# A change to a kernel

A Trainium2 kernel in Tile for eight cores. Each change is traced through the code before it is run; then its result is given, and at the end why.

## The reference

~~~python
import numpy as np
import jax
import jax.numpy as jnp
def _softmax(x, axis=-1):
    return jax.nn.softmax(x, axis=axis)
def _gelu(x):
    return jax.nn.gelu(x, approximate=True)
def _silu(x):
    return jax.nn.silu(x)
def _sigmoid(x):
    return jax.nn.sigmoid(x)
def _layernorm(x, axis=-1, eps=1e-05):
    m = jnp.mean(x, axis=axis, keepdims=True)
    v = jnp.var(x, axis=axis, keepdims=True)
    return (x - m) / jnp.sqrt(v + eps)
def _scatter_add(tgt, idx, src, axis=0):
    return tgt.at[idx].add(src)
def _segment_sum(src, seg, n):
    return jax.ops.segment_sum(src, seg, n)
kernel_name = 'mk_macaron_d1_jaxref_r8_6863ba'
def setup_float32(seed: int=0):
    np.random.seed(seed)
    _w = jnp.asarray
    def _L0_attn_setup():
        import jax, jax.numpy as jnp
        import numpy as np
        D_MODEL, H, DK, DV = (128, 16, 64, 64)
        key = jax.random.key(0)
        ks = jax.random.split(key, 9)
        s = lambda fan_in: 1.0 / np.sqrt(fan_in)
        return {'x': jax.random.normal(ks[0], (2, 256, D_MODEL), dtype=jnp.float32), 'Wq': jax.random.uniform(ks[1], (D_MODEL, H * DK), jnp.float32, -s(D_MODEL), s(D_MODEL)), 'bq': jax.random.uniform(ks[2], (H * DK,), jnp.float32, -s(D_MODEL), s(D_MODEL)), 'Wk': jax.random.uniform(ks[3], (D_MODEL, DK), jnp.float32, -s(D_MODEL), s(D_MODEL)), 'bk': jax.random.uniform(ks[4], (DK,), jnp.float32, -s(D_MODEL), s(D_MODEL)), 'Wv': jax.random.uniform(ks[5], (D_MODEL, DV), jnp.float32, -s(D_MODEL), s(D_MODEL)), 'bv': jax.random.uniform(ks[6], (DV,), jnp.float32, -s(D_MODEL), s(D_MODEL)), 'Wo': jax.random.uniform(ks[7], (H * DV, D_MODEL), jnp.float32, -s(H * DV), s(H * DV)), 'bo': jax.random.uniform(ks[8], (D_MODEL,), jnp.float32, -s(H * DV), s(H * DV))}
    _L0_attn_in = _L0_attn_setup()
    def _L0_ffn_setup():
        import jax, jax.numpy as jnp
        import numpy as np
        K = 2
        key = jax.random.key(0)
        ks = jax.random.split(key, 9)
        B, S, D, O, E = (4, 128, 128, 128, 8)
        sc = 0.02
        return {'x': jax.random.normal(ks[0], (B, S, D), dtype=jnp.float32), 'gate_w': jax.random.normal(ks[1], (D, E), dtype=jnp.float32) * sc, 'gate_b': jax.random.normal(ks[2], (E,), dtype=jnp.float32) * sc, 'w1': jax.random.normal(ks[3], (E, D, O), dtype=jnp.float32) * sc, 'b1': jax.random.normal(ks[4], (E, O), dtype=jnp.float32) * sc, 'w2': jax.random.normal(ks[5], (E, O, O), dtype=jnp.float32) * sc, 'b2': jax.random.normal(ks[6], (E, O), dtype=jnp.float32) * sc, 'w3': jax.random.normal(ks[7], (E, O, O), dtype=jnp.float32) * sc, 'b3': jax.random.normal(ks[8], (E, O), dtype=jnp.float32) * sc}
    _L0_ffn_in = _L0_ffn_setup()
    _d = {'L0_attn_x': _L0_attn_in['x'], 'L0_attn_Wq': _L0_attn_in['Wq'], 'L0_attn_bq': _L0_attn_in['bq'], 'L0_attn_Wk': _L0_attn_in['Wk'], 'L0_attn_bk': _L0_attn_in['bk'], 'L0_attn_Wv': _L0_attn_in['Wv'], 'L0_attn_bv': _L0_attn_in['bv'], 'L0_attn_Wo': _L0_attn_in['Wo'], 'L0_attn_bo': _L0_attn_in['bo'], 'L0_ffn_gate_w': _L0_ffn_in['gate_w'], 'L0_ffn_gate_b': _L0_ffn_in['gate_b'], 'L0_ffn_w1': _L0_ffn_in['w1'], 'L0_ffn_b1': _L0_ffn_in['b1'], 'L0_ffn_w2': _L0_ffn_in['w2'], 'L0_ffn_b2': _L0_ffn_in['b2'], 'L0_ffn_w3': _L0_ffn_in['w3'], 'L0_ffn_b3': _L0_ffn_in['b3']}
    _x0 = _d['L0_attn_x']
    _d['L0_attn_x'] = jax.random.normal(jax.random.fold_in(jax.random.key(0), 1), (8, 512, 128), dtype=_x0.dtype)
    del _x0
    return _d
def reference_float32(L0_attn_x, L0_attn_Wq, L0_attn_bq, L0_attn_Wk, L0_attn_bk, L0_attn_Wv, L0_attn_bv, L0_attn_Wo, L0_attn_bo, L0_ffn_gate_w, L0_ffn_gate_b, L0_ffn_w1, L0_ffn_b1, L0_ffn_w2, L0_ffn_b2, L0_ffn_w3, L0_ffn_b3):
    def _L0_attn_ref(x, Wq, bq, Wk, bk, Wv, bv, Wo, bo):
        import jax, jax.numpy as jnp
        import numpy as np
        D_MODEL, H, DK, DV = (128, 16, 64, 64)
        B, S, _ = x.shape
        q = (x @ Wq + bq).reshape(B, S, H, DK)
        k = x @ Wk + bk
        v = x @ Wv + bv
        scores = jnp.einsum('bshd,btd->bhst', q, k) / np.sqrt(DK).astype(x.dtype)
        w = jax.nn.softmax(scores, axis=-1)
        out = jnp.einsum('bhst,btd->bshd', w, v).reshape(B, S, H * DV)
        return out @ Wo + bo
    def _L0_ffn_ref(x, gate_w, gate_b, w1, b1, w2, b2, w3, b3):
        import jax, jax.numpy as jnp
        import numpy as np
        K = 2
        E = gate_w.shape[-1]
        logits = jnp.einsum('bsd,de->bse', x, gate_w) + gate_b
        probs = jax.nn.softmax(logits, axis=1)
        vals, idx = jax.lax.top_k(probs, K)
        h = jax.nn.relu(jnp.einsum('bsd,edo->ebso', x, w1) + b1[:, None, None, :])
        h = jax.nn.relu(jnp.einsum('ebso,eop->ebsp', h, w2) + b2[:, None, None, :])
        y = jax.nn.relu(jnp.einsum('ebso,eop->ebsp', h, w3) + b3[:, None, None, :])
        onehot = jax.nn.one_hot(idx, E, dtype=x.dtype)
        w_tok = jnp.einsum('bske,bsk->bse', onehot, vals)
        ind = onehot.max(axis=2)
        v = jnp.einsum('ebso,bse->eo', y, w_tok)
        out = jnp.einsum('bse,eo->bso', ind, v)
        return out
    x = L0_attn_x
    x = x + 0.5 * _L0_ffn_ref(_layernorm(x, axis=-1), L0_ffn_gate_w, L0_ffn_gate_b, L0_ffn_w1, L0_ffn_b1, L0_ffn_w2, L0_ffn_b2, L0_ffn_w3, L0_ffn_b3)
    x = x + _L0_attn_ref(_layernorm(x, axis=-1), L0_attn_Wq, L0_attn_bq, L0_attn_Wk, L0_attn_bk, L0_attn_Wv, L0_attn_bv, L0_attn_Wo, L0_attn_bo)
    x = x + 0.5 * _L0_ffn_ref(_layernorm(x, axis=-1), L0_ffn_gate_w, L0_ffn_gate_b, L0_ffn_w1, L0_ffn_b1, L0_ffn_w2, L0_ffn_b2, L0_ffn_w3, L0_ffn_b3)
    return x
_drawn_inputs = setup_float32
def setup_float32(seed=0):
    import zlib
    import numpy as np
    out = dict(_drawn_inputs(seed))
    spreads = {}
    factors = {'L0_attn_Wq': 4.941,
     'L0_attn_bq': 8.0,
     'L0_attn_Wk': 5.005,
     'L0_attn_bk': 64.0,
     'L0_attn_Wv': 2.986,
     'L0_attn_bo': 9.178,
     'L0_ffn_gate_b': 64.0,
     'L0_ffn_w1': 8.0,
     'L0_ffn_b1': 8.0,
     'L0_ffn_w2': 8.0,
     'L0_ffn_b2': 8.0,
     'L0_ffn_w3': 4.378,
     'L0_attn_bv': 4.343}
    for name, (base, spread) in spreads.items():
        noise = np.random.default_rng([zlib.crc32(name.encode()), seed]).standard_normal(out[name].shape)
        drawn = base * np.exp(spread * noise) if base else spread * noise
        out[name] = jnp.asarray(drawn.astype(out[name].dtype))
    for name, factor in factors.items():
        out[name] = (out[name] * factor).astype(out[name].dtype)
    return out
def setup_inputs():
    return {k: jnp.asarray(v).astype(jnp.bfloat16) for k, v in setup_float32(0).items()}
def reference(**inputs):
    out = reference_float32(**{k: v.astype(jnp.float32) for k, v in inputs.items()})
    return jax.tree.map(lambda v: v.astype(jnp.bfloat16), out)
~~~

## The kernel

This version passes the check below. Lines that stand in the diff are not repeated here, as marked.

~~~python
from concourse import mybir
ACT = mybir.ActivationFunctionType
ALU = mybir.AluOpType
AX = mybir.AxisListType
ENG = mybir.EngineType
F32 = mybir.dt.float32
BF = mybir.dt.bfloat16
F16 = mybir.dt.float16
ALL = [list(range(8))]
def input_shard_spec():
    return {"L0_attn_x": (("core_a", "core_b", "hbm"), None, None)}
def kernel(tc, ins, outs):
    nc = tc.nc
# ... lines 14 to 223 stand in the diff
                for u in range(4):
                    pr = g * 4 + u
                    nc.tensor.matmul(qp[:, u, :], wq[:, pr * 128:(pr + 1) * 128], xaT[:, j * 128:(j + 1) * 128], start=True, stop=True)
                qT = rot.tile([128, 4, 128], F16, name="qT")
                nc.vector.tensor_tensor(qT[:], qp[:], biasT[:, 16 + g * 4:20 + g * 4].unsqueeze(2).to_broadcast([128, 4, 128]), ALU.add)
                qTs[i] = qT
            def scores(i, c):
                if c == 0:
                    wts[i] = rot.tile([128, 4, 2, 4, 128], BF, name="wt_att")
                sc = psc.tile([128, 2, 512], F32, name="sc")
                for ab in range(2):
# ... lines 235 to 247 stand in the diff
                av = avs[i, ab]
                rc = rot.tile([128, 4], F32, name="rc")
                nc.vector.reciprocal(rc[:], av[:, :, 64])
                nc.vector.tensor_tensor(ons[i][:, :, ab, :], av[:, :, 0:64], rc[:].unsqueeze(2).to_broadcast([128, 4, 64]), ALU.mult)
            def otr(i):
                ot = pm.tile([128, 4, 128], F16, name="m")
                for u in range(4):
                    nc.tensor.transpose(ot[:, u, :], ons[i][:, u].rearrange("p a d -> p (a d)"), id16[:])
                oT = rot.tile([128, 4, 128], F16, name="oT")
                nc.vector.tensor_copy(oT[:], ot[:])
# ... lines 258 to 335 stand in the diff
~~~

## The check

Each version is built for the chip and then run in the instruction-level simulator with its race detector on. The run must end, and the outputs must be finite and agree with the reference within bounds. A version can fail by a data race, a semaphore race, a deadlock, NaN or inf, wrong values, a read of memory that it has not written, or a refusal by the build. The simulator fills memory that was never written with NaN and refuses most reads of bytes that still belong to an earlier tile. Tile gives a tile its slot at its first write; tiles of one tag take their slots in the order in which the code first writes them, while other ready work may be reordered; a deadlock over slots is found when the kernel is built. The race detector takes semaphore waits and drains, with what follows from them, as order. Queue order serves between TensorE's matmuls and transposes, except in the row-tile case below; on another engine it does not order a compute instruction's write after an earlier compute instruction's read, whatever the distance. It also counts as data races, when nothing orders them, two engines on one PSUM bank and 32-partition quadrant, reads included; two matmuls from different row tiles of one tiling mode into one bank and quadrant; and two Pool instructions in which different Q7 cores both read or both write the same 16 partitions, the cores being counted from each operand's start partition. A wait on an engine's compute instruction covers its earlier compute instructions. Most reads of SBUF or PSUM bytes last written under another tensor's name are refused, padding included.

## Change 1, to the kernel above

~~~diff
--- before.py
+++ after.py
@@ -14,210 +14,265 @@
     out = outs[0]
     I = ins
     with tc.sbuf_pool(name="const", bufs=1) as cst, tc.sbuf_pool(name="work", bufs=1) as wk, tc.sbuf_pool(name="rot", bufs=2) as rot:
+        ve = {n: cst.tile([128, 128], BF, name=f"ve{n}") for n in "ac"}
+        xall = cst.tile([128, 8, 512], BF, name="xall")
+        iall = cst.tile([128, 8, 512], BF, name="iall")
         nc.scalar.preload_act_table_set("natural_log_exp_and_others")
-        x = cst.tile([128, 4, 128], BF, name="x")
-        nc.sync.dma_start(x[:], I["L0_attn_x"].rearrange("b (p j) d -> p (b j) d", j=4))
-        rows = cst.tile([32, 128], BF, name="rows")
-        nc.gpsimd.dma_start(rows[0:8, :], I["L0_ffn_b1"][:, :])
-        nc.gpsimd.dma_start(rows[8:16, :], I["L0_ffn_b2"][:, :])
-        nc.gpsimd.dma_start(rows[16:24, :], I["L0_attn_bq"].rearrange("(r c) -> r c", c=128))
-        w1 = cst.tile([128, 8, 128], BF, name="w1")
-        w2 = cst.tile([128, 8, 128], BF, name="w2")
-        w3 = cst.tile([128, 8, 128], BF, name="w3")
-        gw = cst.tile([128, 8], BF, name="gw")
-        nc.sync.dma_start(w1[:], I["L0_ffn_w1"].rearrange("e d o -> d e o"))
-        nc.sync.dma_start(gw[:], I["L0_ffn_gate_w"][:, :])
-        nc.sync.dma_start(w2[:], I["L0_ffn_w2"].rearrange("e d o -> d e o"))
-        nc.sync.dma_start(w3[:], I["L0_ffn_w3"].rearrange("e d o -> d e o"))
-        nb3 = cst.tile([128, 8, 128], BF, name="nb3")
-        nc.gpsimd.dma_start(nb3[:].rearrange("p e o -> p (e o)"), I["L0_ffn_b3"].rearrange("(a e) o -> a (e o)", a=1).to_broadcast([128, 1024]))
-        b3r = cst.tile([8, 128], BF, name="b3r")
-        nc.gpsimd.dma_start(b3r[:], I["L0_ffn_b3"][:, :])
-        bv = cst.tile([1, 64], BF, name="bv")
-        nc.gpsimd.dma_start(bv[:], I["L0_attn_bv"].rearrange("(a e) -> a e", a=1))
-        bo = cst.tile([1, 128], BF, name="bo")
-        nc.gpsimd.dma_start(bo[:], I["L0_attn_bo"].rearrange("(a e) -> a e", a=1))
-        wk2 = cst.tile([128, 2, 64], BF, name="wk2")
-        nc.sync.dma_start(wk2[:, 0, :], I["L0_attn_Wk"][:, :])
-        wv = cst.tile([128, 64], BF, name="wv")
-        nc.sync.dma_start(wv[:], I["L0_attn_Wv"][:, :])
-        wq = cst.tile([128, 1024], BF, name="wq")
-        nc.sync.dma_start(wq[:], I["L0_attn_Wq"][:, :])
-        wo = cst.tile([128, 8, 128], BF, name="wo")
-        nc.sync.dma_start(wo[:], I["L0_attn_Wo"].rearrange("(c p) o -> p c o", p=128))
-        warm = cst.tile([128, 512], BF, name="warm")
-        nc.vector.memset(warm[:], 0.0)
-        id32 = cst.tile([128, 128], F32, name="id32")
-        nc.gpsimd.memset(id32[:], 1.0)
-        nc.gpsimd.affine_select(out=id32[:], in_=id32[:], compare_op=ALU.is_equal, fill=0.0, base=0, pattern=[[-1, 128]], channel_multiplier=1)
-        id16 = cst.tile([128, 128], F16, name="id16")
-        nc.vector.tensor_copy(id16[:], id32[:])
-        idb = cst.tile([128, 128], BF, name="idb")
-        nc.vector.tensor_copy(idb[:], id32[:])
-        ones = cst.tile([1, 128], BF, name="ones")
-        nc.vector.memset(ones[:], 1.0)
-        onec = cst.tile([128, 1], BF, name="onec")
-        nc.vector.memset(onec[:], 1.0)
-        eps = cst.tile([128, 1], F32, name="eps")
-        nc.vector.memset(eps[:], 1e-5)
-        mask8 = cst.tile([128, 8, 8], BF, name="mask8")
-        nc.gpsimd.memset(mask8[:], 1.0)
-        nc.gpsimd.affine_select(out=mask8[:], in_=mask8[:], compare_op=ALU.is_equal, fill=0.0, base=0, pattern=[[1, 8], [-1, 8]], channel_multiplier=0)
-        nc.gpsimd.tensor_scalar(nb3[:], nb3[:], -1.0, None, ALU.mult)
-        nc.gpsimd.tensor_copy(wk2[:, 1, :], wk2[:, 0, :])
-        biasT = cst.tile([128, 24], F32, name="biasT")
-        def stats(src, st, mv, j):
-            nc.vector.bn_stats(st[:, j, :], src)
-            nc.vector.bn_aggr(mv[:, j, :], st[:, j, :])
-        def rstd_of(rstd, mv, js):
-            nc.scalar.activation(rstd[:, js], mv[:, js, 1], ACT.Ln, bias=eps[:])
-            nc.scalar.activation(rstd[:, js], rstd[:, js], ACT.Exp, scale=-0.5)
-        def ln_tiles(nm):
-            return (wk.tile([128, 4, 6], F32, name=f"st{nm}"), wk.tile([128, 4, 2], F32, name=f"mv{nm}"), wk.tile([128, 4], F32, name=f"rstd{nm}"))
-        def ffn(src, mv, rstd, nm, mid=None):
-            with tc.psum_pool(name=f"pa{nm}", bufs=1) as pa, tc.psum_pool(name=f"pb{nm}", bufs=4) as pb:
-                xn = wk.tile([128, 4, 128], F32, name="xn")
-                hi = wk.tile([128, 4, 128], F16, name="hi")
-                lo = wk.tile([128, 4, 128], F16, name="lo")
-                hT = wk.tile([128, 512], F16, name="hT")
-                lT = wk.tile([128, 512], F16, name="lT")
-                tp = pa.tile([128, 512], F16, name="tp")
-                for j in range(4):
-                    nc.vector.tensor_scalar(hi[:, j, :], src[:, j, :], mv[:, j, 0:1], rstd[:, j:j + 1], ALU.subtract, ALU.mult)
-                    nc.tensor.transpose(tp[:, j * 128:(j + 1) * 128], hi[:, j, :], id16[:])
-                nc.vector.tensor_copy(hT[:], tp[:])
-                for j in range(4):
-                    nc.gpsimd.tensor_scalar(xn[:, j, :], src[:, j, :], mv[:, j, 0:1], rstd[:, j:j + 1], ALU.subtract, ALU.mult)
-                nc.gpsimd.tensor_tensor(lo[:], xn[:], hi[:], ALU.subtract)
-                if mid is not None:
-                    mid()
-                h1 = wk.tile([128, 8, 512], BF, name="h1")
-                h2 = wk.tile([128, 8, 512], BF, name="h2")
-                y = wk.tile([128, 8, 512], BF, name="y")
-                wm = wk.tile([128, 4, 8, 8], BF, name="wm")
-                iT = wk.tile([64, 512], BF, name="iT")
-                ws = wk.tile([8, 1], F32, name="ws")
-                vp = pa.tile([8, 128], F32, name="vp")
-                def layer12(e, layer, eng):
-                    ps = pb.tile([128, 512], F32, name="ps")
-                    w, s_, dst = (w1, None, h1) if layer == 0 else (w2, h1, h2)
-                    nc.tensor.matmul(ps[:], w[:, e, :], hT[:] if layer == 0 else s_[:, e, :], start=True, stop=True)
-                    b = biasT[:, layer * 8 + e:layer * 8 + e + 1]
-                    if eng == "a":
-                        nc.scalar.activation(dst[:, e, :], ps[:], ACT.Relu, bias=b)
-                    else:
-                        nc.vector.tensor_scalar(dst[:, e, :], ps[:], b, 0.0, ALU.add, ALU.max)
-                def layer3(e):
-                    ps = pb.tile([128, 4, 128], F32, name="ps")
-                    for j in range(4):
-                        nc.tensor.matmul(ps[:, j, :], h2[:, e, j * 128:(j + 1) * 128], w3[:, e, :], start=True, stop=True)
-                    nc.vector.tensor_tensor(y[:, e, :].rearrange("p (j o) -> p j o", j=4), ps[:], nb3[:, e, :].unsqueeze(1).to_broadcast([128, 4, 128]), ALU.max)
-                def vmm(e):
-                    for j in range(4):
-                        nc.tensor.matmul(vp[:], wm[:, j, e, :], y[:, e, j * 128:(j + 1) * 128], start=(j == 0 and e == 0), stop=(j == 3 and e == 7))
-                def gate():
-                    tp2 = pa.tile([128, 512], F16, name="tp")
-                    for j in range(4):
-                        nc.tensor.transpose(tp2[:, j * 128:(j + 1) * 128], lo[:, j, :], id16[:])
-                    nc.vector.tensor_copy(lT[:], tp2[:])
-                    lg = pa.tile([8, 512], F32, name="lg")
-                    nc.tensor.matmul(lg[:], gw[:], hT[:], start=True, stop=False)
-                    nc.tensor.matmul(lg[:], gw[:], lT[:], start=False, stop=True)
-                    nmx = wk.tile([8, 1], F32, name="nmx")
-                    nc.vector.tensor_reduce(nmx[:], lg[:], axis=AX.X, op=ALU.max, negate=True)
-                    ex = wk.tile([8, 512], F32, name="ex")
-                    sm = wk.tile([8, 1], F32, name="sm")
-                    nc.scalar.activation(ex[:], lg[:], ACT.Exp, bias=nmx[:], accum_out=sm[:])
-                    rs = wk.tile([8, 1], F32, name="rs")
-                    nc.vector.reciprocal(rs[:], sm[:])
-                    dg = wk.tile([8, 8], F32, name="dg")
-                    nc.vector.tensor_scalar(dg[:], id32[0:8, 0:8], rs[:], None, ALU.mult)
-                    pt = pa.tile([128, 4, 8], F32, name="lg")
-                    for j in range(4):
-                        nc.tensor.matmul(pt[:, j, :], ex[:, j * 128:(j + 1) * 128], dg[:], start=True, stop=True)
-                    t8 = wk.tile([128, 4, 8], F32, name="t8")
-                    for j in range(4):
-                        nc.vector.max(t8[:, j, :], pt[:, j, :])
-                    ind = wk.tile([128, 4, 8], BF, name="ind")
-                    nc.vector.tensor_tensor(ind[:], pt[:], t8[:, :, 1:2].to_broadcast([128, 4, 8]), ALU.is_ge)
-                    wh = wk.tile([128, 4, 8], BF, name="wh")
-                    nc.vector.scalar_tensor_tensor(wh[:], pt[:], 0.5, ind[:], ALU.mult, ALU.mult)
-                    for j in range(4):
-                        nc.gpsimd.tensor_tensor(wm[:, j], mask8[:], wh[:, j, :].unsqueeze(2).to_broadcast([128, 8, 8]), ALU.mult)
-                    indr = wk.tile([128, 4, 8, 8], BF, name="indr")
-                    for j in range(4):
-                        nc.gpsimd.tensor_copy(indr[:, j], ind[:, j, :].unsqueeze(1).to_broadcast([128, 8, 8]))
-                    ip = pa.tile([64, 512], BF, name="tp")
-                    for j in range(4):
-                        nc.tensor.transpose(ip[:, j * 128:(j + 1) * 128], indr[:, j].rearrange("p a b -> p (a b)"), idb[:])
-                    nc.vector.tensor_copy(iT[:], ip[:])
-                    wsp = pa.tile([8, 1], F32, name="lg")
-                    for j in range(4):
-                        nc.tensor.matmul(wsp[:], wh[:, j, :], onec[:], start=j == 0, stop=j == 3)
-                    nc.vector.tensor_copy(ws[:], wsp[:])
-                for i in range(8 + 5):
-                    if i < 8:
-                        layer12(i, 0, "a" if i not in (0, 1) else "v")
-                    if i == 2:
-                        gate()
-                    if 0 <= i - 1 < 8:
-                        layer12(i - 1, 1, "a" if i - 1 != 7 else "v")
-                    if 0 <= i - 2 < 8:
-                        layer3(i - 2)
-                    if 0 <= i - 5 < 8:
-                        vmm(i - 5)
-                vf = wk.tile([8, 128], F32, name="vf")
-                vm = wk.tile([8, 2, 128], BF, name="vm")
-                nc.vector.scalar_tensor_tensor(vf[:], b3r[:], ws[:], vp[:], ALU.mult, ALU.add)
-                nc.vector.tensor_copy(vm[:, 0, :], vf[:])
-                nc.vector.tensor_tensor(vm[:, 1, :], vf[:], vm[:, 0, :], ALU.subtract)
-                ve = wk.tile([64, 2, 128], BF, name=f"ve{nm}")
-                with tc.collective(replica_groups=ALL, shared_outs=[ve[:]], sems=1) as cc:
-                    (recv,) = cc.sems
-                    inc = cc.remote_dma_broadcast_einops(ve[:], vm[:], remote_sem=recv, repeat="R p h f -> S (R p) h f")
-                    cc.wait_inc(recv, inc, acquire=[ve[:]])
-            return iT, ve
-        with tc.psum_pool(name="pz", bufs=1) as pz:
-            wps = pz.tile([128, 512], F32, name="wps")
-            for i in range(8):
-                nc.tensor.matmul(wps[:], warm[:, 0:128], warm[:], start=True, stop=True)
-            bt = pz.tile([128, 24], BF, name="bt")
-            nc.tensor.transpose(bt[:], rows[0:24, :], idb[0:24, 0:24])
-            nc.vector.tensor_copy(biasT[:], bt[:])
-        sta, mva, rstda = ln_tiles("a")
+        with tc.collective(replica_groups=ALL, shared_outs=[ve["a"][:], ve["c"][:], xall[:], iall[:]], sems=4) as cc, \
+                tc.manual_schedule(engines={ENG.PE, ENG.Activation, ENG.DVE, ENG.Pool}):
+            body(tc, nc, I, out, cst, wk, rot, cc, ve, xall, iall)
+def body(tc, nc, I, out, cst, wk, rot, cc, ve, xall, iall):
+    sem = dict(zip("acxi", cc.sems))
+    x = cst.tile([128, 4, 128], BF, name="x")
+    nc.sync.dma_start(x[:], I["L0_attn_x"].rearrange("b (p j) d -> p (b j) d", j=4))
+    rows = cst.tile([32, 128], BF, name="rows")
+    w1 = cst.tile([128, 8, 128], BF, name="w1")
+    w2 = cst.tile([128, 8, 128], BF, name="w2")
+    w3 = cst.tile([128, 8, 128], BF, name="w3")
+    gw = cst.tile([128, 8], BF, name="gw")
+    nb3 = cst.tile([128, 8, 128], BF, name="nb3")
+    b3r = cst.tile([8, 128], BF, name="b3r")
+    bvp = cst.tile([128, 64], BF, name="bvp")
+    bop = cst.tile([128, 128], BF, name="bop")
+    wk2 = cst.tile([128, 2, 64], BF, name="wk2")
+    wv = cst.tile([128, 64], BF, name="wv")
+    wq = cst.tile([128, 1024], BF, name="wq")
+    wo = cst.tile([128, 8, 128], BF, name="wo")
+    nc.sync.dma_start(rows[0:8, :], I["L0_ffn_b1"][:, :])
+    nc.sync.dma_start(rows[8:16, :], I["L0_ffn_b2"][:, :])
+    nc.sync.dma_start(w1[:], I["L0_ffn_w1"].rearrange("e d o -> d e o"))
+    nc.sync.dma_start(rows[16:24, :], I["L0_attn_bq"].rearrange("(r c) -> r c", c=128))
+    nc.sync.dma_start(w2[:], I["L0_ffn_w2"].rearrange("e d o -> d e o"))
+    nc.sync.dma_start(w3[:], I["L0_ffn_w3"].rearrange("e d o -> d e o"))
+    nc.sync.dma_start(nb3[:].rearrange("p e o -> p (e o)"), I["L0_ffn_b3"].rearrange("(a e) o -> a (e o)", a=1).to_broadcast([128, 1024]))
+    nc.sync.dma_start(gw[:], I["L0_ffn_gate_w"][:, :])
+    nc.sync.dma_start(b3r[:], I["L0_ffn_b3"][:, :])
+    nc.sync.dma_start(wk2[:, 0, :], I["L0_attn_Wk"][:, :])
+    nc.sync.dma_start(wk2[:, 1, :], I["L0_attn_Wk"][:, :])
+    nc.sync.dma_start(wv[:], I["L0_attn_Wv"][:, :])
+    nc.sync.dma_start(wq[:], I["L0_attn_Wq"][:, :])
+    nc.sync.dma_start(wo[:], I["L0_attn_Wo"].rearrange("(c p) o -> p c o", p=128))
+    warm = cst.tile([128, 512], BF, name="warm")
+    nc.vector.memset(warm[:], 0.0)
+    eps = cst.tile([128, 1], F32, name="eps")
+    nc.vector.memset(eps[:], 1e-5)
+    onec = cst.tile([128, 1], BF, name="onec")
+    nc.vector.memset(onec[:], 1.0)
+    id32 = cst.tile([128, 128], F32, name="id32")
+    nc.gpsimd.memset(id32[:], 1.0)
+    nc.gpsimd.affine_select(out=id32[:], in_=id32[:], compare_op=ALU.is_equal, fill=0.0, base=0, pattern=[[-1, 128]], channel_multiplier=1)
+    mask8 = cst.tile([128, 8, 8], BF, name="mask8")
+    nc.gpsimd.memset(mask8[:], 1.0)
+    nc.gpsimd.affine_select(out=mask8[:], in_=mask8[:], compare_op=ALU.is_equal, fill=0.0, base=0, pattern=[[1, 8], [-1, 8]], channel_multiplier=0)
+    row0 = cst.tile([128, 128], BF, name="row0")
+    nc.gpsimd.memset(row0[:], 0.0)
+    nc.gpsimd.memset(row0[0:1, :], 1.0)
+    nc.gpsimd.memset(bvp[:], 0.0)
+    nc.gpsimd.memset(bop[:], 0.0)
+    nc.sync.dma_start(bvp[0:1, :], I["L0_attn_bv"].rearrange("(a e) -> a e", a=1))
+    nc.sync.dma_start(bop[0:1, :], I["L0_attn_bo"].rearrange("(a e) -> a e", a=1))
+    id16 = cst.tile([128, 128], F16, name="id16")
+    nc.vector.tensor_copy(id16[:], id32[:])
+    idb = cst.tile([128, 128], BF, name="idb")
+    nc.vector.tensor_copy(idb[:], id32[:])
+    kT = wk.tile([128, 512], F16, name="kT")
+    va = wk.tile([128, 4, 65], F16, name="va")
+    nc.vector.memset(va[:, :, 64:65], 1.0)
+    biasT = cst.tile([128, 24], F32, name="biasT")
+    class LN:
+        def __init__(s, nm):
+            s.st = wk.tile([128, 4, 6], F32, name=f"st{nm}")
+            s.mv = wk.tile([128, 4, 2], F32, name=f"mv{nm}")
+            s.rs = wk.tile([128, 4], F32, name=f"rstd{nm}")
+            s.nm = wk.tile([128, 4], F32, name=f"nmean{nm}")
+        def stats(s, src, j):
+            nc.vector.bn_stats(s.st[:, j, :], src)
+            nc.vector.bn_aggr(s.mv[:, j, :], s.st[:, j, :])
+        def rstd(s, lo, hi):
+            js = slice(lo, hi)
+            nc.scalar.activation(s.rs[:, js], s.mv[:, js, 1], ACT.Ln, bias=eps[:])
+            nc.scalar.activation(s.rs[:, js], s.rs[:, js], ACT.Exp, scale=-0.5)
+        def negm(s, lo, hi):
+            nc.vector.tensor_scalar(s.nm[:, lo:hi], s.mv[:, lo:hi, 0], -1.0, None, ALU.mult)
+        def norm(s, dst, src, j):
+            nc.vector.tensor_scalar(dst, src, s.mv[:, j, 0:1], s.rs[:, j:j + 1], ALU.subtract, ALU.mult)
+        def norm_pool(s, dst, src, j):
+            nc.gpsimd.tensor_scalar(dst, src, s.nm[:, j:j + 1], s.rs[:, j:j + 1], ALU.add, ALU.mult)
+    xn = wk.tile([128, 4, 128], F32, name="xn")
+    hi = wk.tile([128, 4, 128], F16, name="hi")
+    lo = wk.tile([128, 4, 128], F16, name="lo")
+    hT = wk.tile([128, 512], F16, name="hT")
+    lT = wk.tile([128, 512], F16, name="lT")
+    h1 = wk.tile([128, 8, 512], BF, name="h1")
+    h2 = wk.tile([128, 8, 512], BF, name="h2")
+    y = wk.tile([128, 8, 512], BF, name="y")
+    iTs = {n: wk.tile([128, 512], BF, name=f"iT{n}") for n in "ac"}
+    def ffn(nm, pa, pb):
+        iT = iTs[nm]
+        wm = wk.tile([128, 4, 8, 8], BF, name="wm")
+        vp = pa.tile([8, 128], F32, name="vp")
+        G = {}
+        def layer12(e, layer, eng):
+            ps = pb.tile([128, 512], F32, name="ps")
+            w, s_, dst = (w1, None, h1) if layer == 0 else (w2, h1, h2)
+            nc.tensor.matmul(ps[:], w[:, e, :], hT[:] if layer == 0 else s_[:, e, :], start=True, stop=True)
+            b = biasT[:, layer * 8 + e:layer * 8 + e + 1]
+            if eng == "a":
+                nc.scalar.activation(dst[:, e, :], ps[:], ACT.Relu, bias=b)
+            else:
+                nc.vector.tensor_scalar(dst[:, e, :], ps[:], b, 0.0, ALU.add, ALU.max)
+        def layer3(e):
+            ps = pb.tile([128, 4, 128], F32, name="ps")
+            for j in range(4):
+                nc.tensor.matmul(ps[:, j, :], h2[:, e, j * 128:(j + 1) * 128], w3[:, e, :], start=True, stop=True)
+            nc.vector.tensor_tensor(y[:, e, :].rearrange("p (j o) -> p j o", j=4), ps[:], nb3[:, e, :].unsqueeze(1).to_broadcast([128, 4, 128]), ALU.max)
+        def vmm(e):
+            for j in range(4):
+                nc.tensor.matmul(vp[:], wm[:, j, e, :], y[:, e, j * 128:(j + 1) * 128], start=(j == 0 and e == 0), stop=(j == 3 and e == 7))
+        def gate1():
+            nc.gpsimd.tensor_tensor(lo[:], xn[:], hi[:], ALU.subtract)
+        def gate2():
+            tp2 = pa.tile([128, 512], F16, name="tp")
+            for j in range(4):
+                nc.tensor.transpose(tp2[:, j * 128:(j + 1) * 128], lo[:, j, :], id16[:])
+            nc.vector.tensor_copy(lT[:], tp2[:])
+        def gate3():
+            lg = pa.tile([8, 512], F32, name="lg")
+            nc.tensor.matmul(lg[:], gw[:], hT[:], start=True, stop=False)
+            nc.tensor.matmul(lg[:], gw[:], lT[:], start=False, stop=True)
+            nmx = wk.tile([8, 1], F32, name="nmx")
+            nc.vector.tensor_reduce(nmx[:], lg[:], axis=AX.X, op=ALU.max, negate=True)
+            ex = wk.tile([8, 512], F32, name="ex")
+            sm = wk.tile([8, 1], F32, name="sm")
+            nc.scalar.activation(ex[:], lg[:], ACT.Exp, bias=nmx[:], accum_out=sm[:])
+            G["ex"], G["sm"] = ex, sm
+        def gate4():
+            rs = wk.tile([8, 1], F32, name="rs")
+            nc.vector.reciprocal(rs[:], G["sm"][:])
+            dg = wk.tile([8, 8], F32, name="dg")
+            nc.vector.tensor_scalar(dg[:], id32[0:8, 0:8], rs[:], None, ALU.mult)
+            pt = pa.tile([128, 4, 8], F32, name="lg")
+            for j in range(4):
+                nc.tensor.matmul(pt[:, j, :], G["ex"][:, j * 128:(j + 1) * 128], dg[:], start=True, stop=True)
+            t8 = wk.tile([128, 4, 8], F32, name="t8")
+            for j in range(4):
+                nc.vector.max(t8[:, j, :], pt[:, j, :])
+            ind = wk.tile([128, 4, 8], BF, name="ind")
+            nc.vector.tensor_tensor(ind[:], pt[:], t8[:, :, 1:2].to_broadcast([128, 4, 8]), ALU.is_ge)
+            wh = wk.tile([128, 4, 8], BF, name="wh")
+            nc.vector.scalar_tensor_tensor(wh[:], pt[:], 0.5, ind[:], ALU.mult, ALU.mult)
+            for j in range(4):
+                nc.gpsimd.tensor_tensor(wm[:, j], mask8[:], wh[:, j, :].unsqueeze(2).to_broadcast([128, 8, 8]), ALU.mult)
+            indr = wk.tile([128, 4, 16, 8], BF, name="indr")
+            for j in range(4):
+                nc.gpsimd.tensor_copy(indr[:, j], ind[:, j, :].unsqueeze(1).to_broadcast([128, 16, 8]))
+            G["indr"], G["wh"] = indr, wh
+        def gate5():
+            ip = pa.tile([128, 512], BF, name="tp")
+            for j in range(4):
+                nc.tensor.transpose(ip[:, j * 128:(j + 1) * 128], G["indr"][:, j].rearrange("p a b -> p (a b)"), idb[:])
+            nc.vector.tensor_copy(iT[:], ip[:])
+            if nm == "c":
+                cc.remote_dma_broadcast_einops(iall[:], iT[:], remote_sem=sem["i"], repeat="R p f -> S p R f")
+        def wsum():
+            wsp = pa.tile([8, 1], F32, name="lg")
+            for j in range(4):
+                nc.tensor.matmul(wsp[:], G["wh"][:, j, :], onec[:], start=j == 0, stop=j == 3)
+            ws = wk.tile([8, 1], F32, name="ws")
+            nc.vector.tensor_copy(ws[:], wsp[:])
+            G["ws"] = ws
+        gate1()
+        for i in range(10):
+            if i < 8:
+                layer12(i, 0, "a" if i not in (1, 3) else "v")
+            if i == 5:
+                gate3()
+            if 0 <= i - 1 < 8:
+                layer12(i - 1, 1, "a")
+            if 0 <= i - 2 < 8:
+                layer3(i - 2)
+            if i == 4:
+                gate2()
+            if i == 6:
+                gate4()
+            if i == 8:
+                wsum()
+            if i == 9:
+                for e in range(6):
+                    vmm(e)
+                gate5()
+        vmm(6)
+        vmm(7)
+        ws = G["ws"]
+        vf = wk.tile([8, 128], F32, name="vf")
+        vh = wk.tile([8, 128], BF, name=f"vh{nm}")
+        vl = wk.tile([8, 128], BF, name=f"vl{nm}")
+        pat = "R p f -> S (R p) f"
+        nc.vector.scalar_tensor_tensor(vh[:], b3r[:], ws[:], vp[:], ALU.mult, ALU.add)
+        i1 = cc.remote_dma_broadcast_einops(ve[nm][0:64, :], vh[:], remote_sem=sem[nm], repeat=pat)
+        nc.vector.scalar_tensor_tensor(vf[:], b3r[:], ws[:], vp[:], ALU.mult, ALU.add)
+        nc.vector.tensor_tensor(vl[:], vf[:], vh[:], ALU.subtract)
+        i2 = cc.remote_dma_broadcast_einops(ve[nm][64:128, :], vl[:], remote_sem=sem[nm], repeat=pat)
+        return i1 + i2
+    def dummies(t, k, n=512):
+        for _ in range(k):
+            nc.tensor.matmul(t[:, 0:n], warm[:, 0:128], warm[:, 0:n], start=True, stop=True)
+    with tc.psum_pool(name="pa1", bufs=1, reuse_waits="tile") as pa, tc.psum_pool(name="pb1", bufs=4, reuse_waits="tile") as pb:
+        wps = pa.tile([128, 512], F32, name="wps")
+        dummies(wps, 6)
+        bt = pa.tile([128, 24], BF, name="lg")
+        L = LN("a")
+        L.stats(x[:, 0, :], 0)
+        L.stats(x[:, 1, :], 1)
+        L.rstd(0, 2)
+        L.stats(x[:, 2, :], 2)
+        L.stats(x[:, 3, :], 3)
+        L.rstd(2, 4)
+        L.negm(0, 4)
+        tp = pa.tile([128, 512], F16, name="tp")
         for j in range(4):
-            stats(x[:, j, :], sta, mva, j)
-        rstd_of(rstda, mva, slice(0, 4))
-        iT, ve = ffn(x, mva, rstda, "a")
-        x1 = cst.tile([128, 4, 128], F32, name="x1")
-        x2 = cst.tile([128, 4, 128], F32, name="x2")
-        xaT = wk.tile([128, 512], F16, name="xaT")
-        stb, mvb, rstdb = ln_tiles("b")
-        with tc.psum_pool(name="px", bufs=1) as px:
-            xp = px.tile([128, 4, 128], F32, name="xp")
-            nc.tensor.matmul(xp[:].rearrange("p a b -> p (a b)"), idb[:], x[:].rearrange("p a b -> p (a b)"), start=True, stop=True)
-            for j in range(4):
-                for h in range(2):
-                    nc.tensor.matmul(xp[:, j, :], iT[:, j * 128:(j + 1) * 128], ve[:, h, :], start=False, stop=True, skip_group_check=True)
-            for j in range(4):
-                stats(xp[:, j, :], stb, mvb, j)
-            rstd_of(rstdb, mvb, slice(0, 4))
+            L.norm(hi[:, j, :], x[:, j, :], j)
+            L.norm_pool(xn[:, j, :], x[:, j, :], j)
+            nc.tensor.transpose(tp[:, j * 128:(j + 1) * 128], hi[:, j, :], id16[:])
+            if j == 1:
+                nc.scalar.copy(hT[:, 0:256], tp[:, 0:256])
+        nc.tensor.transpose(bt[:], rows[0:24, :], idb[0:24, 0:24])
+        nc.vector.tensor_copy(hT[:, 256:512], tp[:, 256:512])
+        nc.vector.tensor_copy(biasT[:], bt[:])
+        dummies(wps, 2)
+        nc.vector.tensor_scalar(nb3[:], nb3[:], -1.0, None, ALU.mult)
+        inc_a = ffn("a", pa, pb)
+        dummies(wps, 8)
+    with tc.psum_pool(name="px", bufs=1, reuse_waits="tile") as px:
+        acc = px.tile([128, 4, 128], F32, name="acc")
+        accf = acc[:].rearrange("p a b -> p (a b)")
+        nc.tensor.matmul(accf, idb[:], x[:].rearrange("p a b -> p (a b)"), start=True, stop=True)
+        cc.wait_inc(sem["a"], inc_a, acquire=[ve["a"][:]])
+        LC = LN("c")
+        x2 = wk.tile([128, 4, 128], F32, name="x2")
+        with tc.psum_pool(name="psc", bufs=2, reuse_waits="tile") as psc, tc.psum_pool(name="pav", bufs=2, reuse_waits="tile") as pav, \
+                tc.psum_pool(name="pm", bufs=1, reuse_waits="tile") as pm:
+            for j in range(4):
+                nc.tensor.matmul(acc[:, j, :], iTs["a"][:, j * 128:(j + 1) * 128], ve["a"][:], start=False, stop=True, skip_group_check=True)
+            L = LN("b")
             xa = wk.tile([128, 4, 128], F16, name="xa")
-            tp = px.tile([128, 512], F16, name="tpx")
-            for j in range(4):
-                nc.vector.tensor_scalar(xa[:, j, :], xp[:, j, :], mvb[:, j, 0:1], rstdb[:, j:j + 1], ALU.subtract, ALU.mult)
-                nc.tensor.transpose(tp[:, j * 128:(j + 1) * 128], xa[:, j, :], id16[:])
-            nc.vector.tensor_copy(xaT[:], tp[:])
-            nc.scalar.copy(x1[:], xp[:])
-        kT = wk.tile([128, 512], F16, name="kT")
-        va = wk.tile([128, 4, 65], F16, name="va")
-        nc.vector.memset(va[:, :, 64:65], 1.0)
-        stc, mvc, rstdc = ln_tiles("c")
-        with tc.psum_pool(name="psc", bufs=2) as psc, tc.psum_pool(name="pav", bufs=2) as pav, tc.psum_pool(name="pm", bufs=1) as pm, \
-                tc.manual_schedule(engines={ENG.PE, ENG.Activation, ENG.DVE}):
+            xaT = wk.tile([128, 512], F16, name="xaT")
+            L.stats(acc[:, 0, :], 0)
+            L.stats(acc[:, 1, :], 1)
+            L.rstd(0, 2)
+            L.stats(acc[:, 2, :], 2)
+            L.stats(acc[:, 3, :], 3)
+            L.rstd(2, 4)
+            dm = psc.tile([128, 2, 512], F32, name="sc")
+            dummies(dm[:, 0, :], 4)
+            tpa = pav.tile([128, 512], F16, name="av")
+            for j in range(4):
+                L.norm(xa[:, j, :], acc[:, j, :], j)
+                nc.tensor.transpose(tpa[:, j * 128:(j + 1) * 128], xa[:, j, :], id16[:])
+                if j == 1:
+                    nc.scalar.copy(xaT[:, 0:256], tpa[:, 0:256])
             steps = [(j, g) for j in range(4) for g in range(2)]
             qTs, wts, avs, ons, oTs = {}, {}, {}, {}, {}
-            acc = pm.tile([128, 4, 128], F32, name="acc")
             def qproj(i):
                 j, g = steps[i]
                 qp = pm.tile([128, 4, 128], F32, name="m")
@@ -235,13 +290,18 @@
                     pr_ = slice(ab * 64, ab * 64 + 64)
                     nc.tensor.matmul(sc[:, ab, :], kT[pr_, c * 128:(c + 1) * 128], qTs[i][pr_].rearrange("p a b -> p (a b)"), start=True, stop=True)
                 nc.scalar.activation(wts[i][:, c].rearrange("p a h s -> p (a h s)"), sc[:].rearrange("p a s -> p (a s)"), ACT.Exp, scale=0.125)
-            def av_mm(i, ab, us):
-                if us[0] == 0:
+            def av_mm(i, ab, cs=(0, 1, 2, 3)):
+                if cs[0] == 0:
                     avs[i, ab] = pav.tile([128, 4, 65], F32, name="av")
                 av = avs[i, ab]
-                for u in us:
-                    for c in range(4):
-                        nc.tensor.matmul(av[:, u, :], wts[i][:, c, ab, u, :], va[:, c, :], start=c == 0, stop=c == 3)
+                if len(cs) == 4:
+                    for u in range(4):
+                        for c in range(4):
+                            nc.tensor.matmul(av[:, u, :], wts[i][:, c, ab, u, :], va[:, c, :], start=c == 0, stop=c == 3)
+                else:
+                    for c in cs:
+                        for u in range(4):
+                            nc.tensor.matmul(av[:, u, :], wts[i][:, c, ab, u, :], va[:, c, :], start=c == 0 and u == 0, stop=True, skip_group_check=True)
             def norm(i, ab):
                 if ab == 0:
                     ons[i] = rot.tile([128, 4, 2, 64], F16, name="on")
@@ -258,78 +318,97 @@
                 oTs[i] = oT
             def womm(i):
                 j, g = steps[i]
-                if g == 0:
-                    nc.tensor.matmul(acc[:, j, :], ones[:], bo[:], start=True, stop=False)
                 for u in range(4):
-                    nc.tensor.matmul(acc[:, j, :], oTs[i][:, u, :], wo[:, g * 4 + u, :], start=False, stop=(g == 1 and u == 3))
+                    nc.tensor.matmul(acc[:, j, :], oTs[i][:, u, :], wo[:, g * 4 + u, :], start=False, stop=True, skip_group_check=True)
                 if g == 1:
-                    nc.vector.tensor_tensor(x2[:, j, :], acc[:, j, :], x1[:, j, :], ALU.add)
-                    stats(x2[:, j, :], stc, mvc, j)
+                    LC.stats(acc[:, j, :], j)
             kp = pav.tile([128, 512], F32, name="av")
-            nc.tensor.matmul(kp[:], wk2[:].rearrange("p a b -> p (a b)"), xaT[:], start=True, stop=True)
-            nc.scalar.copy(kT[:], kp[:])
+            wk2f = wk2[:].rearrange("p a b -> p (a b)")
+            nc.tensor.matmul(kp[:, 0:256], wk2f, xaT[:, 0:256], start=True, stop=True)
+            nc.scalar.copy(kT[:, 0:256], kp[:, 0:256])
             qproj(0)
+            nc.vector.tensor_copy(xaT[:, 256:512], tpa[:, 256:512])
+            nc.tensor.matmul(kp[:, 256:512], wk2f, xaT[:, 256:512], start=True, stop=True)
+            scores(0, 0)
+            nc.vector.tensor_copy(kT[:, 256:512], kp[:, 256:512])
+            nc.tensor.matmul(accf, row0[:], bop[:].unsqueeze(1).to_broadcast([128, 4, 128]), start=False, stop=True, skip_group_check=True)
             vps = pav.tile([128, 4, 64], F32, name="av")
+            nc.tensor.matmul(vps[:], row0[:], bvp[:].unsqueeze(1).to_broadcast([128, 4, 64]), start=True, stop=True)
             for c in range(4):
-                nc.tensor.matmul(vps[:, c, :], ones[:], bv[:], start=True, stop=False)
-                nc.tensor.matmul(vps[:, c, :], xaT[:, c * 128:(c + 1) * 128], wv[:], start=False, stop=True)
+                nc.tensor.matmul(vps[:, c, :], xaT[:, c * 128:(c + 1) * 128], wv[:], start=False, stop=True, skip_group_check=True)
             nc.vector.tensor_copy(va[:, :, 0:64], vps[:])
             n = len(steps)
-            for i in range(n + 1):
-                if i < n:
+            for i in range(n):
+                if i > 0:
                     scores(i, 0)
                 if i >= 2:
                     otr(i - 2)
                 if i >= 1:
-                    av_mm(i - 1, 0, (0, 1, 2, 3))
+                    av_mm(i - 1, 0)
                     norm(i - 1, 0)
-                if i < n:
-                    scores(i, 1)
+                scores(i, 1)
                 if i >= 2:
                     womm(i - 2)
                 if i + 1 < n:
                     qproj(i + 1)
-                if i < n:
-                    scores(i, 2)
+                scores(i, 2)
                 if i >= 1:
-                    av_mm(i - 1, 1, (0, 1, 2, 3))
+                    av_mm(i - 1, 1)
                     norm(i - 1, 1)
-                if i < n:
-                    scores(i, 3)
-                if i == 7:
-                    rstd_of(rstdc, mvc, slice(0, 3))
-            otr(n - 1)
-            womm(n - 1)
-            rstd_of(rstdc, mvc, slice(3, 4))
-        xs = wk.tile([128, 512], BF, name="xs")
-        xall = wk.tile([128, 8, 512], BF, name="xall")
-        iall = wk.tile([64, 8, 512], BF, name="iall")
-        def send(dst, src, pat):
-            with tc.collective(replica_groups=ALL, shared_outs=[dst], sems=1) as cc:
-                (recv,) = cc.sems
-                inc = cc.remote_dma_broadcast_einops(dst, src, remote_sem=recv, repeat=pat)
-                cc.wait_inc(recv, inc, acquire=[dst])
-        def mid():
+                scores(i, 3)
+            i = n - 1
+            LC.rstd(0, 3)
+            LC.negm(0, 3)
+            av_mm(i, 0, (0, 1, 2))
+            otr(i - 1)
+            av_mm(i, 1, (0, 1, 2))
+            for j in range(3):
+                LC.norm(hi[:, j, :], acc[:, j, :], j)
+            nc.scalar.copy(x2[:, 0:3, :], acc[:, 0:3, :])
+            for j in range(3):
+                LC.norm_pool(xn[:, j, :], x2[:, j, :], j)
+            womm(i - 1)
+            av_mm(i, 0, (3,))
+            norm(i, 0)
+            av_mm(i, 1, (3,))
+            norm(i, 1)
+            tp = pm.tile([128, 512], F16, name="m")
+            for j in range(3):
+                nc.tensor.transpose(tp[:, j * 128:(j + 1) * 128], hi[:, j, :], id16[:])
+            nc.scalar.copy(hT[:, 0:384], tp[:, 0:384])
+            otr(i)
+            womm(i)
+            LC.rstd(3, 4)
+            LC.negm(3, 4)
+            LC.norm(hi[:, 3, :], acc[:, 3, :], 3)
+            nc.scalar.copy(x2[:, 3, :], acc[:, 3, :])
+            LC.norm_pool(xn[:, 3, :], x2[:, 3, :], 3)
+            tp3 = pm.tile([128, 128], F16, name="m")
+            nc.tensor.transpose(tp3[:], hi[:, 3, :], id16[:])
+            nc.vector.tensor_copy(hT[:, 384:512], tp3[:])
+            dm = psc.tile([128, 2, 512], F32, name="sc")
+            dummies(dm[:, 0, :], 2)
+        with tc.psum_pool(name="pa2", bufs=1, reuse_waits="tile") as pa, tc.psum_pool(name="pb2", bufs=4, reuse_waits="tile") as pb:
+            xs = wk.tile([128, 512], BF, name="xs")
             nc.gpsimd.tensor_copy(xs[:], x2[:].rearrange("p a b -> p (a b)"))
-            send(xall[:], xs[:], "R p f -> S p R f")
-        iT, ve = ffn(x2, mvc, rstdc, "c", mid)
-        send(iall[:], iT[:], "R p f -> S p R f")
-        ob = wk.tile([128, 8, 512], BF, name="ob")
-        ov = out.rearrange("b (p j) d -> p b (j d)", j=4)
-        with tc.psum_pool(name="pf", bufs=1) as pf:
-            fps = []
-            for b in range(8):
-                fp = pf.tile([128, 4, 128], F32, name=f"fp{b}")
-                nc.tensor.matmul(fp[:].rearrange("p a b -> p (a b)"), idb[:], xall[:, b, :], start=True, stop=True)
-                fps.append(fp)
-            for b in range(8):
-                fp = fps[b]
-                for j in range(4):
-                    for h in range(2):
-                        nc.tensor.matmul(fp[:, j, :], iall[:, b, j * 128:(j + 1) * 128], ve[:, h, :], start=False, stop=True, skip_group_check=True)
-                src = fp[:].rearrange("p a b -> p (a b)")
-                if b % 2 == 0:
-                    nc.scalar.copy(ob[:, b, :], src)
-                else:
-                    nc.vector.tensor_copy(ob[:, b, :], src)
-                nc.sync.dma_start(ov[:, b, :], ob[:, b, :])
+            cc.remote_dma_broadcast_einops(xall[:], xs[:], remote_sem=sem["x"], repeat="R p f -> S p R f")
+            inc_c = ffn("c", pa, pb)
+    ob = wk.tile([128, 8, 512], BF, name="ob")
+    ov = out.rearrange("b (p j) d -> p b (j d)", j=4)
+    with tc.psum_pool(name="pf", bufs=1, reuse_waits="tile") as pf:
+        cc.wait_inc(sem["x"], 16, acquire=[xall[:]])
+        cc.wait_inc(sem["i"], 16, acquire=[iall[:]])
+        cc.wait_inc(sem["c"], inc_c, acquire=[ve["c"][:]])
+        fps = [pf.tile([128, 4, 128], F32, name=f"fp{b}") for b in range(8)]
+        for b in range(8):
+            nc.tensor.matmul(fps[b][:].rearrange("p a b -> p (a b)"), idb[:], xall[:, b, :], start=True, stop=True)
+        for b in range(8):
+            fp = fps[b]
+            for j in range(4):
+                nc.tensor.matmul(fp[:, j, :], iall[:, b, j * 128:(j + 1) * 128], ve["c"][:], start=False, stop=True, skip_group_check=True)
+            src = fp[:].rearrange("p a b -> p (a b)")
+            if b % 2 == 0:
+                nc.scalar.copy(ob[:, b, :], src)
+            else:
+                nc.vector.tensor_copy(ob[:, b, :], src)
+            nc.sync.dma_start(ov[:, b, :], ob[:, b, :])
~~~

### Trace

**1. Inventory, in diff order.**
- Head: `ve["a"]`, `ve["c"]` `[128,128]`, `xall` and `iall` `[128,8,512]` are allocated first. One collective with `sems=4` wraps everything, and the manual schedule now includes Pool.
- Loads: most move to the sync queue. `ones`, `bv` and `bo` give way to `row0`, `bvp` and `bop`.
- - `LN` class: adds `nmean`, which its Pool form of the normalisation uses.
- `ffn`: hoisted tiles, gate split into five parts, `indr` `[128,4,16,8]`, and hi/lo broadcasts on one semaphore.
- First phase: pools `pa1`, `pb1`; `bt` shares tag `lg`.
- Attention: `acc` (pool `px`) now holds the whole residual; `kp`/`xaT`/`kT` are split in halves; `av_mm` gains a c-outer form.
- Tail: `hi`, `xn`, `hT` for the second FFN are made before attention ends.
- Output: three waits, then eight `fp` tiles.

**2. Banks.** `pa1` has tags `wps`, `lg`, `tp`, `vp`: 4, plus `pb1` 4, total 8. In attention: `acc` 1, `sc` two slots of 4096 bytes = 4, `av` 2, `m` 1, total 8. In the second FFN: `acc` 1, `vp`/`tp`/`lg` 3, `pb2` 4, total 8. `px` is closed before `pf`, whose eight tags take 8. Every phase fits.

**3. Does program order on four engines lock a slot?** A cycle needs a tile whose last reader is written after the next first write on its slot.
- Tag `av`: `tpa` takes slot 0 and `kp` slot 1. `vps` needs `tpa` free; its last reader, `tensor_copy(xaT[:, 256:512], ...)`, stands earlier. `avs[0,0]` needs `kp` free; `kT[:, 256:512]` was copied earlier.
- In the tail `avs[7,0]` and `avs[7,1]` replace `avs[6,*]`, both normalised inside trip i=7.
- Tag `m`: `qp`, `ot`, `tp`, `tp3` are each copied out before the next is written. `tp` is read by `hT[:, 0:384]` before `otr(7)`.
- `wt_att`, two slots: `wts[2]` is first written at i=2, and `wts[0]` is last read by `av_mm(0,1)` at i=1.
- Tag `lg`: `bt`, `lg`, `pt`, `wsp` have their readers in between; `pt` is finished by `wh` before `wsum`. Tag `tp`: `lT` is copied before `ip`.
All edges point backward in the code.

**4. FFN loop by hand.** i=0 runs only `layer12(0,0)`. i=4 runs `layer12(4,0)`, `layer12(3,1)`, `layer3(2)`, then `gate2`. `gate3` at i=5 finds `lT` written; `gate4` at i=6 reads `G["ex"]`, `G["sm"]`. At i=9 `layer3(7)` reads `h2[7]`, written at i=8; `vmm(0..5)` read `wm` from `gate4`, and `vmm(6)`, `vmm(7)` follow. `start` occurs once on `vp`. Nothing is read early.

**5. Is the 128-row indicator right?** Transposed `indr` puts expert b in row a*8+b, a = 0..15. `vh` from eight ranks of 8 rows fills `ve` rows 0-63, `vl` rows 64-127. One contraction sums hi and lo over ranks and experts, as the two `h` matmuls did. `vh` rounds `b3r*ws+vp`, and `vl = vf - vh` keeps the remainder. The value is kept.

**6. Accumulation in `acc`.** The identity matmul with `start=True` writes all 512 columns; everything later uses `start=False`. The Trainium skill states that a matmul without `first_mm` adds where the bit is set, so `ve`, `bo` and `wo` terms add. Does `bo` enter the attention layernorm? Its matmul follows all four `L.norm(xa...)` reads, so it does not. `row0` has ones on partition 0 only and `bop` holds `bo` there, zeros elsewhere, so the product is `bo` on every token. `vps` is covered likewise by the `bvp` matmul before its partial adds.

**7. The c-outer `av_mm`.** Trip c=0,u=0 has `start=True`; u=1..3 do not. The start clears bits of the whole 2 KiB bank, by the Trainium skill's zero-region rule, so u=1..3 overwrite and c=1,2 add; c=3 comes later. The tile is 1040 bytes, one bank, and no other group starts there. Uninitialised bytes are never added.

**8. Split halves.** `qproj(0)` reads `xaT[:, 0:128]`, copied when j=1. `scores(0,0)` reads `kT[:, 0:128]`, copied. `scores(0,2)` comes after the second halves. The `bvp` and `bop` memsets precede their one-row DMAs as tracked overlapping writes. The two `row0` memsets start at partition 0, so the same core serves partition 0 in both.

**9. Shared PSUM banks.** PE extends `acc` while DVE reads columns for `LC.stats` and ACT copies to `x2`. Same tile, same bank: automatic dependencies serialise two engines per bank, and manual scheduling fixes order without removing them. ACT's `hT[:, 0:256]` read against PE's j=2 transpose is the same case. Score row tiles still go to separate banks, `sc[:,0]` and `sc[:,1]`.

**10. Tail statistics.** `womm(5)`, step (2,1), runs in trip 7, so `mv` columns 0-2 exist before `LC.rstd(0,3)`. `womm(7)` fills column 3 before `LC.rstd(3,4)`. `x2[:, 0:3]` is copied before `norm_pool` reads it; Pool never touches PSUM. `hT` gets 384 then 128 columns before `ffn("c")`.

**11. Semaphores.** `sem["a"]` receives two broadcasts and one wait for `i1 + i2`, so no partial count is consumed. `x` and `i` are waited for with the literal 16 while the returned increments are dropped. Is 16 the full count? The helper's body is not printed. Sixteen is the full completion count the Trainium skill gives for a DMA, but the skill does not say how this broadcast divides it among eight senders, so a residual doubt remains. Each semaphore has one wait, and each destination is written by one phase only.

**12. Operand legality.** `accf` is `[128,512]` against a `[128,4,128]` broadcast operand: both hold 512 columns, within one bank. The shape check of the builder is unseen. DVE instructions have at most one PSUM tensor input: `pt` with `t8`, `av` with `rc`, `vp` with `b3r`.

**13. Weighing.** No certain fault appears. The riskiest new access is the read of `xall` and `iall` behind `wait_inc(..., 16, acquire=...)`; if the true count were larger, a race would follow. For attention the riskiest is `acc` shared by three engines, closed by its single `start=True` and per-bank ordering. The forecast is a pass, with the literal 16 and the mixed operand shape as the main doubts.

Verdict before the run: it passes the check (chance of passing: 72 in 100).

### Result

The version passed the check.

## Why change 1 passed

A near version gave wrong values:

~~~text
AssertionError: relative error 6.463043e-02 > 2e-2
assert 0.0646304295361966 < 0.02
~~~

From that version to this one:

~~~diff
--- before.py
+++ after.py
@@ -302,5 +302,5 @@
                     for c in cs:
                         for u in range(4):
-                            nc.tensor.matmul(av[:, u, :], wts[i][:, c, ab, u, :], va[:, c, :], start=c == 0, stop=True, skip_group_check=True)
+                            nc.tensor.matmul(av[:, u, :], wts[i][:, c, ab, u, :], va[:, c, :], start=c == 0 and u == 0, stop=True, skip_group_check=True)
             def norm(i, ab):
                 if ab == 0:
~~~

The place most easily broken is the new c-outer branch of `av_mm`, used only in the tail for the last step, i=7. There four u groups are open at once in one PSUM bank: `av` is 4 × 65 × 4 = 1040 bytes. The line that keeps it right is `start=c == 0 and u == 0`.

The rule is the Trainium skill's: a starting matmul clears the written bits, not the data, over the whole 2 KiB bank on the quadrants it writes. A matmul without start adds where the bit is set and overwrites where it is clear. Here the one start clears the bank, u=1 to 3 overwrite at c=0, and c=1, 2 and later 3 add.

The near version used `start=c == 0`, so u=1, 2 and 3 each cleared the bits again. After c=0 only u=3 kept its bits; at c=1, u=0, 1 and 2 overwrote their c=0 term. Column 64, the denominator, lost the same term, so `norm` gave a softmax over 384 of 512 keys: finite and plausible, for both `ab`, in token block 3. That fits `relative error 6.463043e-02 > 2e-2`, and the two versions differ in that line alone. The other branch, u outer, finishes each group before the next start, so its start at every c=0 is safe.

On a chip. No chip run of this version is shown, and a pass in the simulator leaves that open.

The trace in hindsight. The forecast was right. Step 7 decided it: it traced the single start, the overwrites for u=1 to 3 and the later adds, and the near run confirms that account.

Step 1 is false in "most move to the sync queue": 7 of the 16 earlier loads moved (three into `rows`, then `nb3`, `b3r`, `bv`, `bo`); nine were there already.

Step 11's doubt over 16 is closed by the settled count: each of eight senders adds 2 to a receiver's semaphore, 16 in all. The pass settles that the build accepts the mixed operand shape of step 12. Steps 3 and 9 rested on unprinted behaviour of the manual schedule. Step 13 named `acc` as attention's riskiest place; the near run broke in `av`.

To carry over. When a change swaps loops so that several accumulation groups are open together in one PSUM bank and quadrant, check that only the first matmul issued there has start, and trace the written bits through the first two trips.
